# A change to a kernel

A Trainium2 kernel in raw Bass. Each change is traced through the code before it is run; then its result is given, and at the end why.

## The inputs

From the reference program:

~~~python
kernel_name = 'mk_prb_d1_jaxref_r8_287ab4'
~~~

The reference program's inputs, by name, type and shape:

~~~text
L0_attn_x: float32 [1, 2048, 128]
L0_attn_Wqkv: float32 [384, 128]
L0_attn_Wout: float32 [128, 128]
L0_attn_bout: float32 [128]
L0_ffn_wqkv: float32 [2, 128, 1536]
L0_ffn_q_scale: float32 [2, 64]
L0_ffn_k_scale: float32 [2, 64]
L0_ffn_wo: float32 [2, 512, 128]
L0_ffn_ln_g: float32 [2, 128]
L0_ffn_ln_b: float32 [2, 128]
L0_ffn_w1: float32 [2, 128, 682]
L0_ffn_b1: float32 [2, 682]
L0_ffn_w2: float32 [2, 341, 128]
L0_ffn_b2: float32 [2, 128]
~~~

## The kernel

This version passes the check below. Parts that the changes do not touch are left out, as marked.

~~~python
from contextlib import ExitStack
import numpy as np
import concourse.bass as bass
import concourse.mybir as mybir
from concourse.alu_op_type import AluOpType as ALU
F32 = mybir.dt.float32
F32R = mybir.dt.float32r
BF16 = mybir.dt.bfloat16
ACT = mybir.ActivationFunctionType
AX = mybir.AxisListType
P = 128
N = 2048
DIM = 128
TILES = N // P
LAYERS = 2
HEADS, DH = 8, 64
HALF = DH // 2
INNER = HEADS * DH
WINDOW = 64
CHUNKS = INNER // P
# ... lines 21 to 25 left out
SPANS = N // WIDE
MASKED = -1e30
PATCH, SHIFT = 20, 2
# ... lines 29 to 33 left out
A_STEP = 2 * BLOCK
# ... lines 35 to 37 left out
W_PART = 3 * INNER // W_PARTS
# ... lines 39 to 42 left out
def constants():
    half_idx = np.arange(0, DH, 2, dtype=np.float32)
    inv_freq = (1.0 / 10000.0 ** (half_idx / DH)).astype(np.float32)
    t = np.arange(N, dtype=np.float32)
    freqs = (t[:, None] * inv_freq[None, :]).astype(np.float32).astype(np.float64)
    base = (half_idx.astype(np.float64) + 0.4 * DH) / (1.4 * DH)
    scale = base[None, :] ** ((t.astype(np.float64)[:, None] - N // 2) / (WINDOW // 2))
    cos, sin = np.cos(freqs), np.sin(freqs)
    def table(parts):
        full = np.stack([np.concatenate(x, 1) for x in parts], 1).astype(np.float32)
        return np.ascontiguousarray(full.reshape(TILES, P, 2, DH).transpose(1, 0, 2, 3))
    qs, ks = scale * QK_SCALE, 1.0 / scale
    cos_t = table([(cos * qs, cos * qs), (cos * ks, cos * ks)])
    sin_t = table([(sin * qs, -sin * qs), (sin * ks, -sin * ks)])
    ident = np.eye(P, dtype=np.float32)
    i = np.arange(P)[:, None] % WINDOW
    j = np.arange(2 * WINDOW)[None, :]
    usual = np.where((j >= i) & (j <= i + WINDOW), 0.0, MASKED)
    first = np.where((j >= WINDOW) & (j <= i + WINDOW), 0.0, MASKED)
    own = np.where(np.arange(P)[:, None] < WINDOW, first, usual)
    mask = np.stack([np.tile(usual, (1, 4)), np.tile(own, (1, 4))], 1)
    center = ident - 1.0 / P
# ... lines 65 to 70 left out
    small = np.concatenate([ident, center, mean, value_mask, head_of], 1).astype(np.float32)
    masks = np.concatenate([ident, mask.reshape(P, -1)], 1).astype(np.float32)
# ... lines 73 to 78 left out
def after(eng, sem, count):
    if not isinstance(count, int) or count > 0:
        eng.wait_ge(sem, count)
def over_tiles(eng, step):
    for t in range(-1, TILES + 2):
        step(t, t % 2)
H_PARTS = [(slice(0, 64), 0), (slice(64, P), 1)]
def is_at(t, value):
    return isinstance(t, int) and t == value
def norm_span(t):
    first = TILES - 2
    return t - first if isinstance(t, int) and first <= t < first + SPANS - 1 else None
def there(t, count=TILES):
    return not isinstance(t, int) or 0 <= t < count
# ... lines 93 to 105 left out
def build(nc, x, a_wqkv_t, a_wout_t, wqkv, q_scale, k_scale, wo, w1, w2, vectors_d,
          cos_d, sin_d, small_d, masks_d, out):
    ctx = ExitStack()
    with ctx:
        def sb(name, shape, dt=F32):
            return ctx.enter_context(nc.sbuf_tensor(name, shape, dt))
        def sem(name):
            return ctx.enter_context(nc.semaphore(name))
        small = sb("small", [P, 4 * P + 4])
        ident, center_w, mean_w = small[:, 0:P], small[:, P:2 * P], small[:, 2 * P:3 * P]
# ... lines 116 to 118 left out
        cos_w = sb("cos_w", [P, TILES, 2, DH])
        sin_w = sb("sin_w", [P, TILES, 2, DH])
        qk_scale = sb("qk_scale", [P, LAYERS, 2, DH])
        a_wqkv_s = sb("a_wqkv_s", [P, 3 * DIM])
        a_wout_s = sb("a_wout_s", [P, DIM])
        wqkv_hi = sb("wqkv_hi", [P, LAYERS, 3 * INNER], F32R)
        wqkv_lo = sb("wqkv_lo", [P, LAYERS, 3 * INNER], F32R)
        wo_s = sb("wo_s", [P, LAYERS, CHUNKS, DIM])
        w1_hi = sb("w1_hi", [P, LAYERS, 2 * HID], F32R)
        w1_lo = sb("w1_lo", [P, LAYERS, 2 * HID], F32R)
        w_raw = sb("w_raw", [P, 3 * INNER])
# ... lines 130 to 135 left out
        x_raw = sb("x_raw", [P, TILES, DIM])
        xn_tok = sb("xn_tok", [P, TILES, DIM])
        stats = sb("stats", [P, TILES, 6])
        mv = sb("mv", [P, TILES, 2])
        ln0 = sb("ln0", [P, TILES])
        rstd0 = sb("rstd0", [P, TILES])
# ... lines 142 to 149 left out
        wqkv_raw = [x1_shift[:, 1:1 + 3 * INNER], w_raw[:]]
# ... lines 151 to 153 left out
        sq = sb("sq", [P, 2 * INNER])
        ss = sb("ss", [P, 2 * HEADS])
        ssc = sb("ssc", [P, 2 * HEADS])
        lnss = sb("lnss", [P, 2 * HEADS])
        rnorm = sb("rnorm", [P, 2 * HEADS])
        qkn = sb("qkn", [P, 2 * INNER])
        rot1 = sb("rot1", [P, 2 * INNER])
        rot2 = sb("rot2", [P, 2 * INNER])
        q_t = sb("q_t", [P, CHUNKS, P])
        k_t = [sb(f"k_t{i}", [P, CHUNKS, WINDOW + P]) for i in range(2)]
        v_tok = [sb(f"v_tok{i}", [P, INNER]) for i in range(2)]
        v_off = [sb(f"v_off{i}", [P, INNER]) for i in range(2)]
        neg_max = sb("neg_max", [P, 8])
        row_sum = sb("row_sum", [P, 8])
        row_inv = sb("row_inv", [P, 8])
# ... lines 169 to 178 stand in the diff
        sum_t = probs_n[:, 4:8, :].rearrange("p a k -> p (a k)")
        out_s = o_t
        flat = {name: b[:].rearrange("p a k -> p (a k)")
                for name, b in (("probs", probs), ("probs_n", probs_n), ("probs_t", probs_t[0]))}
        a_v = [b[0:4 * PATCH, 0:4 * DIM].rearrange("p (j d) -> p j d", j=4) for b in (flat["probs"], o_t)]
        a_pt = flat["probs"][0:4 * PATCH, WIDE:2 * WIDE]
        a_k = flat["probs_n"][:, 0:4 * A_WIN].rearrange("p (h c) -> p h c", h=4)
        a_x = flat["probs_n"][:, WIDE:WIDE + A_WIN]
        a_q = flat["probs_n"][:, WIDE + P:WIDE + P + A_WIN]
        a_rep = flat["probs_t"][:, 0:16 * PATCH].rearrange("p (j r i) -> p j r i", j=4, r=4)
        a_p = flat["probs_t"][:, 16 * PATCH:32 * PATCH].rearrange("p (h k) -> p h k", k=PATCH)
        a_pn = flat["probs_t"][:, 32 * PATCH:48 * PATCH].rearrange("p (h k) -> p h k", k=PATCH)
# ... lines 191 to 195 left out
        ps = ctx.enter_context(nc.psum_tensor("ps", [P, 8 * WIDE], F32))
        def bank(b, n=1):
            return ps[:, b * WIDE:(b + n) * WIDE]
        qk_ps = bank(0, 2)
        v_ps = bank(2)
        s_ps = [bank(3), bank(4)]
        ot_ps = bank(5)
        y_ps = ot_ps
        turn_ps = bank(6, 2)
# ... lines 205 to 229 left out
        h_split = sem("h_split")
# ... lines 231 to 259 left out
        patch_rest_done = sem("patch_rest_done")
        tables_done = sem("tables_done")
        b2_done = sem("b2_done")
        masks_done = sem("masks_done")
        qk_ready = sem("qk_ready")
        v_ready = sem("v_ready")
        sq_done = sem("sq_done")
# ... lines 267 to 275 stand in the diff
        v_off_in = sem("v_off_in")
        s_ready = sem("s_ready")
# ... lines 278 to 287 stand in the diff
        x1_shifted = sem("x1_shifted")
        cen_ready = sem("cen_ready")
        ln_sq_done = sem("ln_sq_done")
        var_ready = sem("var_ready")
        ln_log_done = sem("ln_log_done")
        ln_rstd_done = sem("ln_rstd_done")
        hn_scaled = sem("hn_scaled")
# ... lines 295 to 306 left out
        def _(sp):
# ... lines 308 to 313 left out
            sp.dma_start(cos_w[:], cos_d).then_inc(tab_in, 16)
            sp.dma_start(sin_w[:], sin_d).then_inc(tab_in, 16)
            for part, scale in enumerate((q_scale, k_scale)):
                sp.dma_start(qk_scale[:, :, part, :], scale.partition_broadcast(P)).then_inc(tab_in, 16)
# ... lines 318 to 325 left out
            def shift_values(n, parity):
                after(sp, v_evac, n + 1)
                sp.dma_start(v_off[parity][0:WINDOW, :], v_tok[1 - parity][WINDOW:P, :]).then_inc(v_off_in, 16)
                sp.dma_start(v_off[parity][WINDOW:P, :], v_tok[parity][0:WINDOW, :]).then_inc(v_off_in, 16)
            sp.wait_ge(zeroed, 8)
            for layer in range(LAYERS):
                def step(t, parity):
                    if there(t):
                        shift_values(t + layer * TILES, parity)
                over_tiles(sp, step)
                if layer < LAYERS - 1:
                    sp.wait_ge(rot_done, 2 * TILES * (layer + 1))
                    sp.dma_start(cos_w[:], cos_d).then_inc(tab_in, 16)
                    sp.dma_start(sin_w[:], sin_d).then_inc(tab_in, 16)
# ... lines 340 to 345 left out
        def _(pool):
# ... lines 347 to 350 left out
            pool.memset(v_tok[1][:], 0.0).then_inc(zeroed, 1)
# ... lines 352 to 357 left out
            for table in (cos_w, sin_w):
                for part in range(2):
                    pool.tensor_tensor(table[:, :, part, :], table[:, :, part, :],
                                       qk_scale[:, 0, part, :].unsqueeze(1).broadcast_to([P, TILES, DH]),
                                       ALU.mult).then_inc(tables_done, 1)
# ... lines 363 to 368 left out
            pool.wait_ge(tables_done, 4)
            pool.wait_ge(masks_done, 1)
            pool.wait_ge(xin0_done, SPANS)
            def split_input(layer, g):
                jj = SPANS * layer + g
                pool.wait_ge(h_rounded, 2 * jj + 2)
                for rows, at in H_PARTS:
                    span = slice(at + g * WIDE, at + (g + 1) * WIDE)
                    pool.tensor_tensor(h_lo[rows, span], xin[rows, 1 + g * WIDE:1 + (g + 1) * WIDE], h_hi[rows, span],
                                       ALU.subtract).then_inc(h_split, 1)
            def sum_rotated(n):
                after(pool, x1_shifted, 2 * n - 6)
                after(pool, rot_done, 2 * n + 2)
                for part in range(2):
                    after(pool, qkt_ready, 2 * n + (part - 1))
                    span = slice(part * INNER, (part + 1) * INNER)
# ... lines 385 to 399 stand in the diff
            for layer in range(LAYERS):
# ... lines 401 to 423 stand in the diff
                    pool.wait_ge(h_split, 2 * SPANS)
                    pool.wait_ge(w1_in, 16)
                    for other in range(LAYERS):
                        pool.tensor_copy(w1_hi[:, other, :], w1_raw[:, other, :]).then_inc(w1_split, 1)
                        pool.wait_ge(w1_split, 2 * other + 1)
                        pool.tensor_tensor(w1_lo[:, other, :], w1_raw[:, other, :], w1_hi[:, other, :],
                                           ALU.subtract).then_inc(w1_split, 1)
                    split_wqkv(1)
                    pool.tensor_copy(x_patch[:, PATCHED:N], xin[:, 1 + PATCHED:1 + N]).then_inc(patch_rest_done, 1)
# ... lines 433 to 439 stand in the diff
        @block.tensor
        def _(pe):
            def turn_input(g):
                pe.wait_ge(xn_done, 4 * g + 4)
                if g != 2:
                    after(pe, xin0_done, min(g, 2))
                for q in range(4):
                    mm = pe.transpose(t0_ps[g][:, q * P:(q + 1) * P], xn_tok[:, 4 * g + q, :], ident)
                mm.then_inc(xn_tr, 1)
            def input_tile(n):
                at = n % TILES * P
# ... lines 451 to 457 stand in the diff
                                 (wqkv_hi[:, layer, span], wqkv_lo[:, layer, span]))
                mm.then_inc(qk_ready, 1)
            def turn_patch_probs(t):
                after(pe, a_pn_done, t + 1)
                for g in range(QUADS):
                    mm = pe.transpose(a_tp[0:4 * PATCH, g * P:(g + 1) * P],
                                      a_pn[:, 4 * g:4 * g + 4, :].rearrange("p h k -> p (h k)"), ident)
                mm.then_inc(a_tp_done, 1)
            def patch_scores(t):
                for j in range(4):
                    at = BLOCK * (j // 2) + j % 2
                    for g in range(QUADS):
                        mm = pe.matmul(a_s[32 * j:32 * j + 32, g, :],
# ... lines 471 to 473 left out
                mm.then_inc(a_s_done, 1)
            def weigh_patch_values(t, parity):
# ... lines 476 to 478 left out
                if is_at(t, 0):
                    pe.wait_ge(xin0_done, SPANS)
                for j in range(4):
                    for g in range(QUADS):
                        mm = pe.matmul(a_op[32 * j:32 * j + 32, 32 * g:32 * g + 32],
                                       a_pt[:, g * P + 32 * j:g * P + 32 * j + 32],
                                       a_v[parity][:, j, 32 * g:32 * g + 32], start=True, stop=True)
                mm.then_inc(a_op_done, 1)
# ... lines 487 to 492 left out
            def project_patch_values(t):
                after(pe, a_v_done, t)
                for j in range(4):
                    mm = pe.matmul(a_vr[0:4 * PATCH, j * DIM:(j + 1) * DIM],
                                   a_rep[:, j, :, :].rearrange("p r i -> p (r i)"),
                                   a_wqkv_s[:, 2 * DIM:3 * DIM], start=True, stop=True)
                mm.then_inc(a_vr_done, 1)
            def turn_patch_out(t):
                after(pe, a_o_done, t + 1)
                pe.transpose(a_op[:, P:2 * P], a_o[:], ident).then_inc(a_ot_done, 1)
            def patch_step(t, parity):
# ... lines 504 to 507 left out
                if is_at(t, 1):
# ... lines 509 to 537 left out
            project_qk(0, 1)
            pe.wait_ge(a_out_done, A_STEPS)
            pe.wait_ge(masks_done, 1)
            pe.wait_ge(w_in, 16)
            for layer in range(LAYERS):
                def project_v(n):
                    after(pe, v_evac, n)
# ... lines 545 to 553 stand in the diff
                    mm.then_inc(qkt_ready, 1)
# ... lines 555 to 561 stand in the diff
                            for g in range(2):
                                rows = slice(64 * g, 64 * g + 64)
                                mm = pe.matmul(s_ps[g][w * WINDOW:(w + 1) * WINDOW, c * P:(c + 1) * P],
                                               q_t[rows, c, w * WINDOW:(w + 1) * WINDOW],
                                               k_t[parity][rows, c, w * WINDOW:w * WINDOW + P],
# ... lines 567 to 592 stand in the diff
                        mm = pe.matmul(y_ps[:, 0:P], wo_s[:, layer, c, :], o_t[:, c * P:(c + 1) * P],
                                       start=(c == 0), stop=(c == CHUNKS - 1))
                    mm.then_inc(y_ready, 1)
                def centered(j):
                    jj = SPANS * layer + j
# ... lines 598 to 603 stand in the diff
                    pe.matmul(cen_ps[j % 2], center_w, x1_shift[:, j * WIDE:(j + 1) * WIDE],
                              start=True, stop=True).then_inc(cen_ready, 1)
                def variance(j):
                    jj = SPANS * layer + j
                    after(pe, ln_sq_done, jj + 1)
                    after(pe, ln_log_done, jj)
                    pe.matmul(var_ps, mean_w, ln_sq, start=True, stop=True).then_inc(var_ready, 1)
                def step(t, parity):
                    n = t + layer * TILES
# ... lines 613 to 615 left out
                        scores(n, parity, mask)
                    if there(t - 2):
                        project_out(n - 2)
                    if j is not None:
                        centered(j)
                    if there(t + 2) and not is_at(t, -1):
                        project_qk(layer, n + 2)
# ... lines 623 to 639 stand in the diff
                if layer == LAYERS - 1:
                    pe.wait_ge(patch_rest_done, 1)
                def turn_out(j):
                    after(pe, x2_done, SPANS * layer + j + 1)
                    after(pe, out_done, j)
                    for q in range(4):
                        mm = pe.transpose(tr_ps[:, q * P:(q + 1) * P], sum_t[:, q * P:(q + 1) * P], ident)
                    mm.then_inc(tr_ready, 1)
                def span(j):
                    jj = j + SPANS * layer
                    early = early_tile(layer, j)
                    after(pe, hn_split, 2 * jj + 2)
                    for c, (at, size) in enumerate(HID_PARTS):
# ... lines 653 to 657 left out
                        if is_at(j, 1) and c == 1:
# ... lines 659 to 661 left out
                        if is_at(j, 1) and c == 0:
                            centered(SPANS - 1)
                        if early is not None and c == 1:
# ... lines 665 to 667 left out
                            project_qk(layer + 1, TILES * (layer + 1) + early)
# ... lines 669 to 673 left out
                    for c, (at, size) in enumerate(HID_PARTS):
                        after(pe, hh_done, 3 * jj + (c + 1))
                        mm = pe.matmul(ffn_ps, w2_s[0:size, layer, c, :], hh[c][0:size, :],
                                       start=(c == 0 and layer < LAYERS - 1), stop=(c == 2))
                    mm.then_inc(ffn_ready, 1)
# ... lines 679 to 683 left out
        def _(act):
# ... lines 685 to 710 left out
            def patch_step(t, parity):
# ... lines 712 to 725 left out
                if t in (0, 1):
                    if t == 0:
                        act.wait_ge(wqkv_in[0], 16)
                    round_part(0, t * W_PART)
                if 2 <= t < 2 + SPANS:
                    round_input(0, t - 2)
                if t in (4, 5):
# ... lines 733 to 743 stand in the diff
                    act.wait_ge(const_in, 16)
                    input_rstd(0)
                    take_input(0)
                    input_rstd(1)
                if t == 0:
                    input_rstd(2)
                    input_rstd(3)
# ... lines 751 to 755 left out
                if t == A_STEPS:
                    norms(0)
            over_patches(act, patch_step, in_front)
            inverse_norms(0)
            norms(1)
            for layer in range(LAYERS):
                def take_v(n, parity):
                    after(act, v_ready, n + 1)
                    after(act, v_off_in, 32 * n)
                    act.copy(v_tok[parity][:], v_ps).then_inc(v_evac, 1)
                def take_q(n):
                    after(act, qkt_ready, 2 * n + 1)
                    act.copy(q_t[:], turn_ps[:, 0:INNER].rearrange("p (c q) -> p c q", c=CHUNKS)).then_inc(qkt_evac, 1)
                k_new = turn_ps[:, INNER:].rearrange("p (c k) -> p c k", c=CHUNKS)
                def take_k(n, parity):
                    after(act, qkt_ready, 2 * n + 2)
                    act.copy(k_t[parity][:, :, WINDOW:], k_new).then_inc(qkt_evac, 1)
                def pass_k_on(parity, layers_last):
                    if layers_last:
                        act.memzero(k_t[1 - parity][:, :, 0:WINDOW]).then_inc(qkt_evac, 1)
                    else:
# ... lines 777 to 783 stand in the diff
                                           bias=neg_max[:, k:k + 1], accum_out=row_sum[:, k:k + 1])
                    e.then_inc(probs_done, 1)
                def take_probs(n, parity):
# ... lines 787 to 795 stand in the diff
                    jj = SPANS * layer + j
                    after(act, cen_ready, jj + 1)
                    after(act, ss_done, 2 * TILES * (layer + 1))
                    after(act, var_ready, jj)
                    act.activation(ln_sq, cen_ps[j % 2], ACT.Square).then_inc(ln_sq_done, 1)
                def norm_rstd(j):
                    jj = SPANS * layer + j
                    after(act, var_ready, jj + 1)
                    act.activation(ln_log, var_ps, ACT.Ln, bias=eps_s[:, 0:1]).then_inc(ln_log_done, 1)
                    after(act, ln_log_done, jj + 1)
                    after(act, rot_summed, 2 * TILES * (layer + 1))
                    after(act, hn_scaled, jj - 1)
                    act.activation(ln_rstd[j % 2], ln_log, ACT.Exp, scale=-0.5).then_inc(ln_rstd_done, 1)
                def step(t, parity):
                    n = t + layer * TILES
                    j = norm_span(t)
                    if there(t):
                        exps(n, 0)
# ... lines 814 to 836 stand in the diff
                act.preload_act_table_set("gelu_and_others")
                if layer == 0:
                    act.wait_ge(fw_in, 16 * 5)
                def span(j):
                    jj = j + SPANS * layer
                    early = early_tile(layer, j)
                    for c, (at, size) in enumerate(HID_PARTS):
# ... lines 844 to 849 left out
                        if is_at(j, 1) and c == 0:
                            square(SPANS - 1)
                    if early is not None:
                        norms(TILES * (layer + 1) + early)
                    if early is not None or is_at(j, 1):
                        act.preload_act_table_set("natural_log_exp_and_others")
                        if is_at(j, 1):
                            norm_rstd(SPANS - 1)
                        elif early == 0:
                            inverse_norms(TILES * (layer + 1) + early)
# ... lines 860 to 864 left out
        def _(dve):
# ... lines 866 to 872 left out
            def stage_patches(t):
# ... lines 874 to 876 left out
                for s in range(SHIFT):
                    of = a_x[:, 0:A_STEP].rearrange("p (b i s) -> p b i s", b=2, s=SHIFT)[:, :, :, s]
                    dve.tensor_copy(a_rep.rearrange("p (b s) r i -> p b s r i", s=SHIFT)[:, :, s],
                                    of.unsqueeze(2).broadcast_to([P, 2, 4, PATCH])).then_inc(a_staged, 1)
            def patch_values(t, parity):
                after(dve, a_vr_done, t + 1)
                after(dve, a_op_done, t - 1)
                dve.tensor_tensor(a_v[parity], a_vr[0:4 * PATCH, :].rearrange("p (j d) -> p j d", j=4),
                                  value_mask[0:4 * PATCH, :].unsqueeze(1).broadcast_to([4 * PATCH, 4, DIM]),
                                  ALU.mult).then_inc(a_v_done, 1)
            def patch_differences(t):
# ... lines 888 to 892 left out
                dve.tensor_tensor(a_dif[:].rearrange("p (g h) k -> p g h k", g=4), s4,
                                  a_max[:].rearrange("p (g h) -> p g h", g=4).unsqueeze(3)
                                  .broadcast_to([P, 4, 4, PATCH]), ALU.subtract).then_inc(a_dif_done, 1)
            def put_patches(t):
                after(dve, a_ot_done, t + 1)
                blocks = PATCH_BLOCKS - 2 * (A_STEPS - 1) if is_at(t, A_STEPS - 1) else 2
                for s in range(SHIFT):
                    to = x_patch[:, cols(t * A_STEP, A_STEP)].rearrange("p (b i s) -> p b i s", b=2, s=SHIFT)
                    of = a_op[:, P:2 * P].rearrange("p (b s i) -> p b s i", b=2, s=SHIFT)
                    o = dve.tensor_copy(to[:, 0:blocks, :, s], of[:, 0:blocks, s, 0:PATCH])
                o.then_inc(a_out_done, 1)
            def patch_step(t, parity):
# ... lines 905 to 908 left out
                if there(t, A_STEPS):
# ... lines 910 to 914 left out
                    dve.reciprocal(a_inv[:], a_sum[:]).then_inc(a_inv_done, 1)
                if there(t - 1, A_STEPS):
                    after(dve, a_op_done, t)
                    dve.tensor_copy(a_o[:], a_op[:, 0:DIM]).then_inc(a_o_done, 1)
                if there(t, A_STEPS):
                    after(dve, a_inv_done, t + 1)
                    after(dve, a_tp_done, t)
                    dve.tensor_tensor(a_pn, a_p, a_inv[:].unsqueeze(2).broadcast_to([P, A_HEADS, PATCH]),
                                      ALU.mult).then_inc(a_pn_done, 1)
            def sum_squares(n):
# ... lines 925 to 944 stand in the diff
                                  qk_scale[:, layer, part, :].unsqueeze(1).broadcast_to([P, TILES, DH]),
                                  ALU.mult).then_inc(tables_done, 1)
            def normalize_input(g):
                dve.wait_ge(rstd0_done, g + 1)
                for t in range(4 * g, 4 * g + 4):
                    dve.tensor_scalar(xn_tok[:, t, :], x_raw[:, t, :], mv[:, t, 0:1], rstd0[:, t:t + 1],
                                      ALU.subtract, ALU.mult).then_inc(xn_done, 1)
            def in_front(t):
# ... lines 953 to 957 left out
                    dve.wait_ge(xin0_done, 1)
                if t == 0:
                    normalize_input(1)
                    input_stats(2)
                    input_stats(3)
                    normalize_input(2)
                    normalize_input(3)
# ... lines 965 to 990 stand in the diff
                                      ALU.add).then_inc(x1_done, 1)
                def normalize(j):
                    jj = SPANS * layer + j
                    span = slice(j * WIDE, (j + 1) * WIDE)
                    after(dve, ln_rstd_done, jj + 1)
                    dve.tensor_tensor(hn[:, span], cen_ps[j % 2], ln_rstd[j % 2], ALU.mult).then_inc(hn_scaled, 1)
                    after(dve, hn_scaled, jj + 1)
                    dve.tensor_scalar(hn[:, span], hn[:, span], vec_s[:, layer:layer + 1],
                                      vec_s[:, 2 + layer:3 + layer], ALU.mult, ALU.add).then_inc(hn_done, 1)
                def split_normalized(j):
                    jj = SPANS * layer + j
                    span = slice(j * WIDE, (j + 1) * WIDE)
                    after(dve, hn_done, jj + 1)
                    dve.tensor_copy(hn_hi[:, span], hn[:, span]).then_inc(hn_split, 1)
                    after(dve, hn_split, 2 * jj + 1)
                    dve.tensor_tensor(hn_lo[:, span], hn[:, span], hn_hi[:, span], ALU.subtract).then_inc(hn_split, 1)
                def step(t, parity):
# ... lines 1008 to 1028 stand in the diff
                if layer == 0:
                    dve.wait_ge(fw_in, 16 * 5)
                over_tiles(dve, step)
                if layer == LAYERS - 1:
                    dve.tensor_tensor(b2_out[:], vec_s[:, 5:6], vec_s[:, 6:7], ALU.add).then_inc(b2_done, 1)
                    dve.wait_ge(b2_done, 1)
                def put_out(j):
# ... lines 1036 to 1040 left out
                def span(j):
                    jj = j + SPANS * layer
                    early = early_tile(layer, j)
                    for c, (at, size) in enumerate(HID_PARTS):
                        after(dve, gelu_done, 3 * jj + (c + 1))
                        after(dve, lin_ready, 3 * jj + (c + 1))
                        after(dve, ffn_ready, jj)
                        dve.scalar_tensor_tensor(hh[c][0:size, :], lin_ps[c % 2][0:size, :],
                                                 b1_s[0:size, layer, 0, c:c + 1], gelu_s[c % 2][0:size, :],
                                                 ALU.add, ALU.mult).then_inc(hh_done, 1)
                        if layer < LAYERS - 1 and j == 0 and c > 0:
                            scale_table(layer + 1, cos_w, c - 1)
                        if layer < LAYERS - 1 and j == 1 and c < 2:
# ... lines 1054 to 1064 stand in the diff
                    if layer < LAYERS - 1:
# ... lines 1066 to 1073 stand in the diff
                    if is_at(j, 1):
                        normalize(SPANS - 1)
                for j in range(SPANS):
                    span(j)
                if layer == LAYERS - 1:
                    put_out(SPANS - 1)
def kernel(**inputs):
# ... lines 1081 to 1106 left out
~~~

## The check

Each version is built for the chip and then run in the instruction-level simulator with its race detector on. The run must end, and the outputs must be finite and agree with the reference within bounds. A version can fail by a data race, a semaphore race, a deadlock, NaN or inf, wrong values, a read of memory that it has not written, or a refusal by the build. The simulator fills memory that was never written with NaN and refuses most reads of bytes that still belong to an earlier tile.

## Change 1, to the kernel above

~~~diff
--- before.py
+++ after.py
@@ -169,10 +169,11 @@
         probs = sb("probs", [P, 8, P])
         probs_n = sb("probs_n", [P, 8, P])
         probs_t = [sb("probs_t", [P, 8, P]), w_raw[:, 0:8 * P].rearrange("p (a k) -> p a k", a=8)]
+        o_tok = sb("o_tok", [P, INNER])
         o_t = sb("o_t", [P, INNER])
         def halves(tensor):
             return [tensor[:, 0:WIDE], tensor[:, WIDE:2 * WIDE]]
-        (ln_sq, ln_log), ln_rstd = halves(sq), halves(rot2)
+        (ln_sq, ln_log), ln_rstd = halves(sq), halves(rot1)
         gelu_s = v_off
         hh = probs[:].rearrange("p a k -> p (a k)").rearrange("p (a k) -> p a k", k=WIDE)
         hh = [hh[:, 0, :], hh[:, 1, :], probs_n[:, 0:4, :].rearrange("p a k -> p (a k)")]
@@ -267,9 +268,9 @@
         ss_done = sem("ss_done")
         lnss_done = sem("lnss_done")
         rnorm_done = sem("rnorm_done")
-        qkn_done = sem("qkn_done")
         rot_done = sem("rot_done")
         rot_summed = sem("rot_summed")
+        rot_scaled = sem("rot_scaled")
         qkt_ready = sem("qkt_ready")
         qkt_evac = sem("qkt_evac")
         v_evac = sem("v_evac")
@@ -278,10 +279,11 @@
         max_done = sem("max_done")
         probs_done = sem("probs_done")
         inv_done = sem("inv_done")
-        probs_n_done = sem("probs_n_done")
         pt_ready = sem("pt_ready")
         pt_evac = [sem(f"pt_evac{g}") for g in range(2)]
         ot_ready = sem("ot_ready")
+        o_scaled = sem("o_scaled")
+        o_turned = sem("o_turned")
         ot_evac = sem("ot_evac")
         y_ready = sem("y_ready")
         x1_done = sem("x1_done")
@@ -385,15 +387,15 @@
                     to, first, second = (b[:, span].rearrange("p (h s d) -> p h s d", h=HEADS, s=2)
                                          for b in (qkn, rot1, rot2))
                     pool.tensor_tensor(to, first, second[:, :, ::-1, :], ALU.add).then_inc(rot_summed, 1)
-            def normalize(n, g):
-                after(pool, x1_shifted, 2 * n - 4)
-                after(pool, inv_done, 2 * n + (g + 1))
-                after(pool, pt_ready, 2 * n + (g - 1))
-                pool.tensor_tensor(probs_n[:, 4 * g:4 * g + 4, :], probs[:, 4 * g:4 * g + 4, :],
-                                   row_inv[:, 4 * g:4 * g + 4].unsqueeze(2).broadcast_to([P, 4, P]),
-                                   ALU.mult).then_inc(probs_n_done, 1)
+            def scale_rotated(n):
+                after(pool, rnorm_done, n + 1)
+                for part in range(2):
+                    after(pool, rot_summed, 2 * n + (part + 1))
+                    of = qkn[:, part * INNER:(part + 1) * INNER].rearrange("p (h d) -> p h d", d=DH)
+                    pool.tensor_tensor(of, of, rnorm[:, part * HEADS:(part + 1) * HEADS].unsqueeze(2)
+                                       .broadcast_to([P, HEADS, DH]), ALU.mult).then_inc(rot_scaled, 1)
             def shift_x1(n, t, ended):
-                after(pool, probs_n_done, ended)
+                after(pool, rot_scaled, ended)
                 after(pool, x1_done, n + 1)
                 pool.tensor_copy(x1_shift[0:64, cols(t * P, P)], x1[0:64, cols(t * P, P)]).then_inc(x1_shifted, 1)
                 pool.tensor_copy(x1_shift[64:P, cols(t * P + 1, P)], x1[64:P, cols(t * P, P)]).then_inc(x1_shifted, 1)
@@ -401,23 +403,25 @@
                 n0 = layer * TILES
                 def step(t, parity):
                     n = t + n0
-                    if there(t + 1) and not is_at(t, -1):
+                    if there(t + 1) and (layer == 0 or t >= 0):
                         sum_rotated(n + 1)
-                    if there(t):
-                        for g in range(2):
-                            normalize(n, g)
+                        scale_rotated(n + 1)
                     if layer > 0 and t == 0:
-                        pool.wait_ge(probs_n_done, 2 * n + 2)
+                        pool.wait_ge(rot_scaled, 2 * n + 4)
                         split_input(layer, SPANS - 1)
                         pool.wait_ge(h_split, 2 * SPANS * (layer + 1))
                     if there(t - 2):
-                        shift_x1(n - 2, t - 2, 2 * n + 2 if there(t) else 2 * (n0 + TILES))
+                        shift_x1(n - 2, t - 2, 2 * n + 4 if there(t + 1) else 2 * (n0 + TILES))
                 if layer > 0:
                     pool.wait_ge(tables_done, 4 * (layer + 1))
-                    for g in range(SPANS - 1):
+                    for g in range(SPANS - 2):
                         split_input(layer, g)
+                    pool.wait_ge(h_split, 2 * SPANS * (layer + 1) - 4)
+                    sum_rotated(n0)
+                    scale_rotated(n0)
+                    pool.wait_ge(rot_scaled, 2 * n0 + 2)
+                    split_input(layer, SPANS - 2)
                     pool.wait_ge(h_split, 2 * SPANS * (layer + 1) - 2)
-                    sum_rotated(n0)
                 if layer == 0:
                     for g in range(SPANS):
                         split_input(layer, g)
@@ -433,7 +437,6 @@
                     pool.wait_ge(w1_split, 2 * LAYERS)
                     pool.wait_ge(wqkv_split, LAYERS)
                     pool.wait_ge(patch_rest_done, 1)
-                    sum_rotated(0)
                 over_tiles(pool, step)
                 if layer < LAYERS - 1:
                     pool.wait_ge(x1_shifted, 2 * (n0 + TILES))
@@ -451,7 +454,7 @@
                 return h_hi[:, at:at + P], h_lo[:, at:at + P]
             def project_qk(layer, n):
                 pe.wait_ge(h_split, 2 * (n // (TILES // SPANS)) + 2)
-                after(pe, rot_done, 2 * n)
+                after(pe, sq_done, n)
                 for part in range(2):
                     span = slice(part * INNER, (part + 1) * INNER)
                     mm = matmul3(pe, qk_ps[:, span], input_tile(n),
@@ -545,9 +548,9 @@
                     span = slice(2 * INNER, 3 * INNER)
                     matmul3(pe, v_ps, input_tile(n),
                             (wqkv_hi[:, layer, span], wqkv_lo[:, layer, span])).then_inc(v_ready, 1)
-                def turn(n, part):
-                    after(pe, qkt_evac, 3 * n)
-                    after(pe, rot_summed, 2 * n + (part + 1))
+                def turn(n, part, first):
+                    after(pe, pt_evac[part], n if first else n - 1)
+                    after(pe, rot_scaled, 2 * n + (part + 1))
                     for c in range(CHUNKS):
                         at = part * INNER + c * P
                         mm = pe.transpose(turn_ps[:, at:at + P], qkn[:, at:at + P], ident)
@@ -555,7 +558,7 @@
                 def scores(n, parity, mask):
                     after(pe, qkt_evac, 3 * n + 2)
                     for g in range(2):
-                        after(pe, pt_evac[g], n)
+                        after(pe, probs_done, 2 * n)
                         pe.matmul(s_ps[g], ident_bf, mask, start=True, stop=False, skip_group_check=True)
                     for c in range(CHUNKS):
                         for w in range(2):
@@ -567,26 +570,32 @@
                                                start=False, stop=True, skip_group_check=True)
                                 if c == CHUNKS - 1 and w == 1:
                                     mm.then_inc(s_ready, 1)
-                def turn_probs(n, g):
-                    after(pe, probs_n_done, 2 * n + (g + 1))
-                    for cw in range(4):
-                        mm = pe.transpose(s_ps[g][:, cw * P:(cw + 1) * P], probs_n[:, 4 * g + cw, :], ident)
+                def turn_probs(n, g, last):
+                    after(pe, probs_done, 2 * n + (g + 1))
+                    after(pe, pt_evac[g], n)
+                    if not last:
+                        after(pe, qkt_evac, 3 * n + (4 if g == 0 else 6))
+                    for k in range(4):
+                        mm = pe.transpose(turn_ps[:, (4 * g + k) * P:(4 * g + k + 1) * P], probs[:, 4 * g + k, :], ident)
                     mm.then_inc(pt_ready, 1)
                 def weigh_values(n, parity):
                     after(pe, pt_evac[0], n + 1)
                     after(pe, pt_evac[1], n + 1)
                     after(pe, v_off_in, 32 * n + 32)
                     after(pe, x1_done, n)
+                    for w in range(2):
+                        v = (v_off if w == 0 else v_tok)[parity]
+                        for k in range(HEADS):
+                            head = (2 * (k % CHUNKS) + k // CHUNKS) * DH
+                            mm = pe.matmul(ot_ps[w * WINDOW:(w + 1) * WINDOW, head:head + DH],
+                                           probs_t[parity][:, k, w * WINDOW:(w + 1) * WINDOW],
+                                           v[:, head:head + DH], start=True, stop=True)
+                    mm.then_inc(ot_ready, 1)
+                def turn_out_rows(n):
+                    after(pe, o_scaled, n + 1)
                     for c in range(CHUNKS):
-                        for w in range(2):
-                            v = (v_off if w == 0 else v_tok)[parity]
-                            for h in range(2):
-                                head = (2 * c + h) * DH
-                                mm = pe.matmul(ot_ps[64 * h:64 * h + 64, c * P + w * WINDOW:c * P + (w + 1) * WINDOW],
-                                               v[:, head:head + DH],
-                                               probs_t[parity][:, 4 * h + c, w * WINDOW:(w + 1) * WINDOW],
-                                               start=True, stop=True)
-                    mm.then_inc(ot_ready, 1)
+                        mm = pe.transpose(ot_ps[:, c * P:(c + 1) * P], o_tok[:, c * P:(c + 1) * P], ident)
+                    mm.then_inc(o_turned, 1)
                 def project_out(n):
                     after(pe, ot_evac, n + 1)
                     for c in range(CHUNKS):
@@ -598,6 +607,7 @@
                     last_tile = TILES * layer + 4 * j + 3
                     after(pe, x1_shifted, 2 * last_tile + 2)
                     after(pe, rot_done, 2 * TILES * (layer + 1))
+                    after(pe, sq_done, TILES * (layer + 1))
                     if j > 0:
                         after(pe, v_evac, TILES * (layer + 1))
                     after(pe, hn_scaled, jj - 1)
@@ -623,17 +633,16 @@
                     if there(t - 1):
                         weigh_values(n - 1, 1 - parity)
                     if there(t + 1):
-                        turn(n + 1, 0)
+                        turn(n + 1, 0, t == -1)
+                        project_v(n + 1)
+                        turn(n + 1, 1, t == -1)
+                    if there(t - 1):
+                        turn_out_rows(n - 1)
                     if there(t):
-                        turn_probs(n, 0)
-                    if there(t + 1):
-                        turn(n + 1, 1)
-                    if there(t):
-                        turn_probs(n, 1)
+                        turn_probs(n, 0, t == TILES - 1)
+                        turn_probs(n, 1, t == TILES - 1)
                     if j is not None:
                         variance(j)
-                    if there(t + 1):
-                        project_v(n + 1)
                 over_tiles(pe, step)
                 if layer == 0:
                     pe.wait_ge(fw_in, 16 * 5)
@@ -733,11 +742,14 @@
                     round_part(1, (t - 4) * W_PART)
             def norms(n):
                 after(act, qk_ready, n + 1)
+                after(act, rot_done, 2 * n + 2)
+                after(act, ss_done, 2 * n)
                 act.activation(sq[:], qk_ps, ACT.Square).then_inc(sq_done, 1)
             def inverse_norms(n):
                 after(act, ss_done, 2 * n + 2)
                 act.activation(lnss[:], ssc[:], ACT.Ln, scale=LN_SHIFT).then_inc(lnss_done, 1)
                 after(act, lnss_done, n + 1)
+                after(act, rot_scaled, 2 * n)
                 act.activation(rnorm[:], lnss[:], ACT.Exp, scale=-0.5, bias=eps_s[:, 1:2]).then_inc(rnorm_done, 1)
             def in_front(t):
                 if t == -1:
@@ -777,7 +789,8 @@
                         act.copy(k_t[1 - parity][:, :, 0:WINDOW], k_new[:, :, WINDOW:]).then_inc(qkt_evac, 1)
                 def exps(n, g):
                     after(act, max_done, 2 * n + (g + 1))
-                    after(act, probs_n_done, 2 * n + (g - 1))
+                    after(act, pt_ready, 2 * n + (g - 1))
+                    after(act, inv_done, n)
                     for cw in range(4):
                         k = 4 * g + cw
                         e = act.activation(probs[:, k, :], s_ps[g][:, cw * P:(cw + 1) * P], ACT.Exp,
@@ -787,9 +800,9 @@
                     after(act, pt_ready, 2 * n + 2)
                     after(act, ot_ready, n - 1)
                     act.copy(probs_t[parity][:, 4:8, :],
-                             s_ps[1].rearrange("p (c k) -> p c k", c=4)).then_inc(pt_evac[1], 1)
+                             turn_ps[:, INNER:].rearrange("p (c k) -> p c k", c=4)).then_inc(pt_evac[1], 1)
                 def take_o(n):
-                    after(act, ot_ready, n + 1)
+                    after(act, o_turned, n + 1)
                     after(act, y_ready, n)
                     act.copy(o_t[:], ot_ps).then_inc(ot_evac, 1)
                 def square(j):
@@ -814,23 +827,22 @@
                         exps(n, 1)
                     if j is not None:
                         square(j)
-                    if there(t + 2) and not is_at(t, -1):
-                        norms(n + 2)
                     if there(t + 1):
                         take_q(n + 1)
                         take_k(n + 1, 1 - parity)
-                    if there(t + 2):
-                        inverse_norms(n + 2)
+                        pass_k_on(1 - parity, is_at(t, TILES - 2))
+                    if there(t + 2) and not is_at(t, -1):
+                        norms(n + 2)
+                    if there(t - 1):
+                        take_o(n - 1)
                     if there(t):
                         take_probs(n, parity)
-                    if there(t + 1):
-                        pass_k_on(1 - parity, is_at(t, TILES - 2))
-                    if there(t - 1):
-                        take_o(n - 1)
                     if j is not None:
                         norm_rstd(j)
                     if there(t + 1):
                         take_v(n + 1, 1 - parity)
+                    if there(t + 2):
+                        inverse_norms(n + 2)
                     if layer > 0 and t == -1:
                         round_input(layer, SPANS - 1)
                 over_tiles(act, step)
@@ -925,20 +937,16 @@
                 after(dve, sq_done, n + 1)
                 dve.reduce_sum(ss[:], sq[:].rearrange("p (h d) -> p h d", d=DH), AX.X).then_inc(ss_done, 1)
                 after(dve, ss_done, 2 * n + 1)
+                after(dve, lnss_done, n)
                 dve.tensor_scalar(ssc[:], ss[:], NORM_FLOOR_SQ, None, ALU.max).then_inc(ss_done, 1)
-            def unit(n):
-                after(dve, rnorm_done, n + 1)
-                of = qk_ps.rearrange("p (h d) -> p h d", d=DH)
-                dve.tensor_tensor(of, of, rnorm[:].unsqueeze(2).broadcast_to([P, 2 * HEADS, DH]),
-                                  ALU.mult).then_inc(qkn_done, 1)
-            def rotate(n, t):
-                after(dve, qkn_done, n + 1)
+            def rotate(n, t, table):
+                to = rot1 if table is cos_w else rot2
+                after(dve, qk_ready, n + 1)
                 after(dve, rot_summed, 2 * n)
-                for to, table in ((rot1, cos_w), (rot2, sin_w)):
-                    dve.tensor_tensor(to[:].rearrange("p (a h d) -> p a h d", a=2, d=DH),
-                                      qk_ps.rearrange("p (a h d) -> p a h d", a=2, d=DH),
-                                      table[:, t, :, :].unsqueeze(2).broadcast_to([P, 2, HEADS, DH]),
-                                      ALU.mult).then_inc(rot_done, 1)
+                dve.tensor_tensor(to[:].rearrange("p (a h d) -> p a h d", a=2, d=DH),
+                                  qk_ps.rearrange("p (a h d) -> p a h d", a=2, d=DH),
+                                  table[:, t, :, :].unsqueeze(2).broadcast_to([P, 2, HEADS, DH]),
+                                  ALU.mult).then_inc(rot_done, 1)
             def scale_table(layer, table, part):
                 after(dve, tab_in, 64 + 32 * layer)
                 dve.tensor_tensor(table[:, :, part, :], table[:, :, part, :],
@@ -965,26 +973,36 @@
                 if t == 1:
                     dve.wait_ge(xin0_done, 2)
                 if t == A_STEPS:
+                    dve.wait_ge(tables_done, 4)
+                    rotate(0, 0, cos_w)
+                    rotate(0, 0, sin_w)
                     sum_squares(0)
             over_patches(dve, patch_step, in_front)
-            unit(0)
             put_patches(A_STEPS - 1)
-            dve.wait_ge(tables_done, 4)
-            rotate(0, 0)
+            rotate(1, 1, cos_w)
+            rotate(1, 1, sin_w)
             sum_squares(1)
             for layer in range(LAYERS):
                 def maxima(n, g):
                     after(dve, s_ready, 2 * n + (g + 1))
                     dve.tensor_reduce(neg_max[:, 4 * g:4 * g + 4], s_ps[g].rearrange("p (c k) -> p c k", c=4),
                                       AX.X, ALU.max, negate=True).then_inc(max_done, 1)
-                def invert(n, g):
-                    after(dve, probs_done, 2 * n + (g + 1))
-                    dve.reciprocal(row_inv[:, 4 * g:4 * g + 4], row_sum[:, 4 * g:4 * g + 4]).then_inc(inv_done, 1)
+                def invert(n):
+                    after(dve, probs_done, 2 * n + 2)
+                    dve.reciprocal(row_inv[:], row_sum[:]).then_inc(inv_done, 1)
+                def scale_out(n):
+                    after(dve, ot_ready, n + 1)
+                    after(dve, inv_done, n + 1)
+                    after(dve, o_turned, n)
+                    o = ot_ps.rearrange("p (c h d) -> p c h d", c=CHUNKS, h=2)
+                    inv = row_inv[:].rearrange("p (h c) -> p c h", h=2)
+                    dve.tensor_tensor(o_tok[:].rearrange("p (c h d) -> p c h d", c=CHUNKS, h=2), o,
+                                      inv.unsqueeze(3).broadcast_to([P, CHUNKS, 2, DH]), ALU.mult).then_inc(o_scaled, 1)
                 def take_probs(n, parity):
                     after(dve, pt_ready, 2 * n + 1)
                     after(dve, ot_ready, n - 1)
                     dve.tensor_copy(probs_t[parity][:, 0:4, :],
-                                    s_ps[0].rearrange("p (c k) -> p c k", c=4)).then_inc(pt_evac[0], 1)
+                                    turn_ps[:, 0:INNER].rearrange("p (c k) -> p c k", c=4)).then_inc(pt_evac[0], 1)
                 def residual(n, t):
                     after(dve, y_ready, n + 1)
                     dve.tensor_tensor(x1[:, cols(t * P, P)], y_ps[:, 0:P], xin[:, cols(t * P + 1, P)],
@@ -1008,21 +1026,22 @@
                     n = t + layer * TILES
                     if there(t):
                         maxima(n, 0)
-                    if there(t):
-                        maxima(n, 1)
                     if there(t - 2):
                         residual(n - 2, t - 2)
                     if there(t):
-                        invert(n, 0)
+                        maxima(n, 1)
+                    if there(t + 2) and t >= 0:
+                        rotate(n + 2, t + 2, cos_w)
+                    if there(t - 1):
+                        scale_out(n - 1)
+                    if there(t + 2) and t >= 0:
+                        rotate(n + 2, t + 2, sin_w)
                     if there(t):
-                        invert(n, 1)
+                        take_probs(n, parity)
                     if there(t + 2) and not is_at(t, -1):
                         sum_squares(n + 2)
                     if there(t):
-                        take_probs(n, parity)
-                    if there(t + 2):
-                        unit(n + 2)
-                        rotate(n + 2, t + 2)
+                        invert(n)
                     if norm_span(t - 1) is not None:
                         normalize(norm_span(t - 1))
                         split_normalized(norm_span(t - 1))
@@ -1054,11 +1073,10 @@
                             scale_table(layer + 1, sin_w, c)
                         if is_at(j, 2) and c == 1:
                             split_normalized(SPANS - 1)
-                        if early == 1 and c == 0:
-                            dve.wait_ge(tables_done, 4 * (layer + 2))
-                            rotate(TILES * (layer + 1), 0)
                     if early is not None:
-                        sum_squares(TILES * (layer + 1) + early)
+                        dve.wait_ge(tables_done, 4 * (layer + 2))
+                        rotate(TILES * (layer + 1) + early, early, cos_w)
+                        rotate(TILES * (layer + 1) + early, early, sin_w)
                     if layer == LAYERS - 1 and there(j - 1, SPANS):
                         put_out(j - 1)
                     after(dve, ffn_ready, jj + 1)
@@ -1066,8 +1084,8 @@
                         dve.scalar_tensor_tensor(xin[:, cols(j * WIDE + 1, WIDE)], ffn_ps,
                                                  vec_s[:, 4 + layer:5 + layer], x1[:, cols(j * WIDE, WIDE)],
                                                  ALU.add, ALU.add).then_inc(x2_done, 1)
-                        if early == 0:
-                            unit(TILES * (layer + 1))
+                        if early is not None:
+                            sum_squares(TILES * (layer + 1) + early)
                     else:
                         dve.scalar_tensor_tensor(sum_t, ffn_ps, b2_out[:], x1[:, cols(j * WIDE, WIDE)],
                                                  ALU.add, ALU.add).then_inc(x2_done, 1)
~~~

### Trace

1. Hunks, in order.
- Buffers: `o_tok` is added ([P,512] F32, 2 KiB per partition). `ln_rstd` moves from `rot2` to `rot1`.
- Semaphores: `qkn_done` and `probs_n_done` go; `rot_scaled`, `o_scaled` and `o_turned` come.
- Pool: `normalize` goes; `scale_rotated` multiplies `qkn` in place by `rnorm`. In layer 1, tile 16 is summed between `split_input` of g=1 and g=2.
- PE: `project_qk` waits on `sq_done`. `turn` waits on `pt_evac` and `rot_scaled`. `turn_probs` writes `turn_ps` (banks 6, 7) from raw `probs`. `weigh_values` writes rows of queries; `turn_out_rows` is new; `project_v` moves.
- ACT: `norms`, `inverse_norms` and `exps` get new waits; the step is reordered.
- DVE: `unit` goes; `rotate` reads raw `qk_ps` one table at a time; `scale_out` is new; `invert` handles both halves; the early tiles move.

2. Arithmetic. Scores put chunk c and row group g into probs index k=4g+c, which is head 2c+g. `head = (2 * (k % CHUNKS) + k // CHUNKS) * DH` agrees. The stationary operand is [keys, 64 queries] and the moving one [keys, 64], so the output is query rows w*64 and head columns. `row_inv` viewed `"p (h c) -> p c h"` matches the `c h d` view of `ot_ps`. Transposing `o_tok` per chunk puts 64h+d on partitions and tokens on columns, which `project_out` expects. The `rnorm` factor is constant per head, and rotation is linear within a head, so scaling afterwards gives the same q and k. Values hold.

3. Operands. `scale_out` has one PSUM input and an SBUF output; `rotate` likewise. The PSUM page of the Trainium skill allows VectorE one PSUM tensor input and gives GpSimd none; `scale_rotated` touches only `qkn` and `rnorm`, both in SBUF. The 16 matmuls into bank 5 each have `start=True, stop=True`, so cleared bits lose no partial sum. `o_tok` is fully written by `scale_out` before `turn_out_rows` reads it under `o_scaled`. The total SBUF use cannot be formed, because many allocations are left out; growth is 2 KiB.

4. Banks 0 and 1. Can DVE `rotate` and ACT `norms` read together? `after(act, rot_done, 2 * n + 2)` makes ACT follow both rotations. PE `project_qk(n)` waits `sq_done` n, meaning `norms(n-1)` is finished. The next write therefore follows both readers. `centered` additionally waits `sq_done` 16 and `rot_done` 32. Closed.

5. Banks 6 and 7 at middle tile n=5. `turn(6,0)` waits `pt_evac[0]` 5, so tile 4's probabilities are out. ACT `take_q(6)` makes `qkt_evac` 19; `turn_probs(5,0)` waits 3*5+4=19. `take_k(6)` and `pass_k_on` make 21, and g=1 waits 21. `turn(7,0)` then waits `pt_evac[0]` 6. At t=15 no turn occurs, `last` drops the evacuation wait, and `pt_evac[g]` 15 covers the contents of tile 14. At layer 1, `turn(16,·,True)` waits 16. No reader is left over.

6. Bank 5. `weigh_values(n-1)` waits `x1_done` n-1, the residual of n-2. DVE `scale_out` waits `ot_ready` n; the transposes wait `o_scaled` n; ACT `take_o` waits `o_turned` n; `project_out` waits `ot_evac`; the residual waits `y_ready`. Each access has a semaphore to the one before.

7. `probs`, `neg_max`, sums. `exps(n,0)` waits `pt_ready` 2n-1 and `exps(n,1)` 2n, so the raw halves have been transposed. `scores(n)` waits `probs_done` 2n, so `s_ps` and `neg_max` are free. `row_sum` is protected by `after(act, inv_done, n)`. Could `invert(n)` overwrite `row_inv` under `scale_out(n-1)`? Between them on DVE, `take_probs(n)` waits `pt_ready` 2n+1, which PE issues after `turn_out_rows(n-1)` has waited `o_scaled` n. Ordered.

8. Norm buffers. `ssc` waits `lnss_done` n; `sq` waits `ss_done` 2n; `rnorm` waits `rot_scaled` 2n. `qkn` of n+1 is written after `qkt_ready` 2n+1 and 2n+2, the two turns of tile n. `rot1` and `rot2` wait `rot_summed` 2n. Closed.

9. Is there a cycle at a middle t? PE: scores, `project_out`, `project_qk(n+2)` (needs `norms(n+1)` from t-1), weigh, `turn(n+1)`. The last needs Pool `scale_rotated(n+1)`, which needs `inverse_norms(n+1)` from t-1. DVE rotates n+2 after Pool's sum of n+1, which needs the turns of n. `scale_out(n-1)` needs weigh, already issued. ACT `norms(n+2)` needs DVE's sine rotation, which does not wait for ACT beyond `exps`. DVE `take_probs(n)` then needs the turns, `take_q` and `turn_out_rows`. All arrows point back; no cycle.

10. Front. DVE at `t == A_STEPS` waits `tables_done` 4, then rotates tile 0 after `qk_ready` 1; ACT `norms(0)` follows `rot_done` 2; `project_qk(0, 1)` follows `sq_done` 1. `rotate(1)` waits `rot_summed` 2, from Pool's step at t=-1: `layer == 0` admits it. ACT `norms(1)` waits `rot_done` 4. Pool's printed preamble waits on nothing later on DVE. Some preamble lines are left out.

11. Layer boundary. Early 0 cannot be j=1, since ACT tests j=1 first and then `elif early == 0`; j=2 and j=3 fit. At j=2, DVE `rotate(16)` follows `normalize(3)`, issued at the end of j=1, whose last op waits `hn_scaled`. Thus `ln_rstd` in `rot1` has been read. `norm_rstd` itself waits `rot_summed` 32. At j=3, `rotate(17)` waits `rot_summed` 34: Pool needs only splits g=0 and g=1 before `sum_rotated(16)`. `scale_rotated(16)` needs `rnorm_done` 17, from `sum_squares(16)` after the update of j=2.

12. Would ACT's `norms(17)`, now waiting `rot_done` 36, block a rounding Pool needs? Rounding g=1 needs only span 1; its place on ACT is left out. Rounding g=2 may come after `norms(17)`, and Pool asks for it only after tile 16. The wait values are 12, 34 and 14, matching 8+4, 32+2 and 16-2. At t=0, Pool waits `rot_scaled` 36 before the last split; ACT rounds that span at t=-1. Closed as far as printed.

13. Values. `take_v(n+1)` overwrites v of n-1; ACT has passed `take_o(n-1)`, whose `o_turned` implies `ot_ready` n. SP's `v_off` copies wait `v_evac` behind that. `shift_x1` waits 2n+4 while `there(t+1)`, else 2*(n0+16): at t=15 that is 32, which is reached.

14. Weighing: no broken count, order or operand was found. The riskiest new access is the early `rotate` into `rot1` over `ln_rstd`; it is closed by `normalize(SPANS - 1)` at j=1 preceding it on DVE behind `after(dve, hn_scaled, jj + 1)`. What remains is the unsummed SBUF total and the left-out rounding lines. The forecast is a pass.

Verdict before the run: it passes the check (chance of passing: 83 in 100).

### Result

The version passed the check. It also gave the right result on a Trainium2 chip.

## Why change 1 passed

A near version failed with a data race:

~~~text
PsumBankConflict: PSUM bank conflict (core 0): Activation READ(ps) and the earlier DVE READ(ps) both use PSUM bank 0, partitions 0-31, and nothing orders them: the earlier instruction is DVE instruction #129 and engine Activation is only synchronized with DVE instructions through #123.
Prior Instruction I-6009 : DVE TensorTensor wait:S[qk_ready]>=1 out=[dt.float32@rot2_set:[[1024, 128], [1, 1024]]] in=[dt.float32@ps_set:[[4096, 128], [1, 1024]], dt.float32@sin_w_set:[[2048, 128], [64, 2], [0, 8], [1, 64]]] op=AluOpType.mult  update:S[rot_done]++1
[cut]
~~~

From that version to this one:

~~~diff
--- before.py
+++ after.py
@@ -455,5 +455,4 @@
             def project_qk(layer, n):
                 pe.wait_ge(h_split, 2 * (n // (TILES // SPANS)) + 2)
-                after(pe, rot_done, 2 * n)
                 after(pe, sq_done, n)
                 for part in range(2):
@@ -744,4 +743,5 @@
             def norms(n):
                 after(act, qk_ready, n + 1)
+                after(act, rot_done, 2 * n + 2)
                 after(act, ss_done, 2 * n)
                 act.activation(sq[:], qk_ps, ACT.Square).then_inc(sq_done, 1)
@@ -980,4 +980,6 @@
             over_patches(dve, patch_step, in_front)
             put_patches(A_STEPS - 1)
+            rotate(1, 1, cos_w)
+            rotate(1, 1, sin_w)
             sum_squares(1)
             for layer in range(LAYERS):
@@ -1029,9 +1031,9 @@
                     if there(t):
                         maxima(n, 1)
-                    if there(t + 2):
+                    if there(t + 2) and t >= 0:
                         rotate(n + 2, t + 2, cos_w)
                     if there(t - 1):
                         scale_out(n - 1)
-                    if there(t + 2):
+                    if there(t + 2) and t >= 0:
                         rotate(n + 2, t + 2, sin_w)
                     if there(t):
@@ -1073,5 +1075,7 @@
                             split_normalized(SPANS - 1)
                     if early is not None:
-                        sum_squares(TILES * (layer + 1) + early)
+                        dve.wait_ge(tables_done, 4 * (layer + 2))
+                        rotate(TILES * (layer + 1) + early, early, cos_w)
+                        rotate(TILES * (layer + 1) + early, early, sin_w)
                     if layer == LAYERS - 1 and there(j - 1, SPANS):
                         put_out(j - 1)
@@ -1081,8 +1085,6 @@
                                                  vec_s[:, 4 + layer:5 + layer], x1[:, cols(j * WIDE, WIDE)],
                                                  ALU.add, ALU.add).then_inc(x2_done, 1)
-                        if early == 0:
-                            dve.wait_ge(tables_done, 4 * (layer + 2))
-                            rotate(TILES * (layer + 1), 0, cos_w)
-                            rotate(TILES * (layer + 1), 0, sin_w)
+                        if early is not None:
+                            sum_squares(TILES * (layer + 1) + early)
                     else:
                         dve.scalar_tensor_tensor(sum_t, ffn_ps, b2_out[:], x1[:, cols(j * WIDE, WIDE)],
~~~

The easiest place to break was `qk_ps`, banks 0 and 1. DVE `rotate` and ACT `norms` now both read the raw projection straight after `qk_ready`; the old `unit`, which ran between them, is gone. The rule comes from the message, and the PSUM page agrees: two engines may not access one bank and quadrant at once, reads included.

In the near version `norms` waited only on `qk_ready` and `ss_done`. Its message names DVE #129, which writes `rot2` from `ps` and `sin_w`: the sine rotation of tile 0 (`wait:S[qk_ready]>=1`). An Activation read of bank 0 was ordered with DVE only through #123. The Activation instruction is not printed; likely it is the Square of `norms(0)`.

This version adds `after(act, rot_done, 2 * n + 2)`, so ACT waits for both rotations. `project_qk` can then drop its `rot_done` wait, because `after(pe, sq_done, n)` follows both readers.

DVE must also issue each rotation before `sum_squares` of the same tile, which waits for `sq_done`. Hence `rotate(1, 1, ...)` stands before `sum_squares(1)`, the step rotates only when `t >= 0`, and the early tiles rotate first. The new wait with the old DVE order would have closed a cycle (not run). The chip run also gave the right result.

The trace in hindsight. The forecast was right. Step 4 decided it: ACT follows `rot_done`, and PE follows ACT.

Step 9 is false in "does not wait for ACT beyond `exps`". The sine rotation of n+2 also waits `qk_ready` n+3, whose `project_qk` follows `sq_done` n+2, that is `norms(n+1)`. Before it on DVE, `scale_out(n-1)` needs weighing behind `pt_evac[1]` n, ACT's `take_probs(n-1)`. Both belong to the previous trip, so the finding of no cycle stands.

Steps 10, 11 and 12 rested partly on left-out lines: the preamble, `early_tile` and the place of the rounding. Step 14 named `rot1` as the riskiest access; the near failure was in `ps`. The pass settles the unsummed SBUF total and the rounding doubt for this version.

To carry over. When a change lets two engines read one PSUM bank straight from the same ready semaphore, look for a wait that orders the two reads, and then check that each engine's issue order can still satisfy it.
